# A change to a kernel

A Trainium2 kernel in raw Bass. Each change is traced through the code before it is run; then its result is given, and at the end why.

## The inputs

From the reference program:

~~~python
kernel_name = 'mk_adaln_d1_jaxref_r8_dee7d3'
~~~

The reference program's inputs, by name, type and shape:

~~~text
L0_attn_hidden_states: float32 [16, 256, 256]
L0_attn_wq_a: float32 [192, 256]
L0_attn_q_norm_w: float32 [192]
L0_attn_wq_b: float32 [3072, 192]
L0_attn_wkv_a: float32 [128, 256]
L0_attn_kv_norm_w: float32 [64]
L0_attn_wkv_b: float32 [4096, 64]
L0_attn_wo: float32 [256, 2048]
L0_ffn_router_weight: float32 [256]
L0_ffn_router_bias: float32 [1]
L0_ffn_w1: float32 [256, 1024]
L0_ffn_b1: float32 [1024]
L0_ffn_w2: float32 [1024, 256]
L0_ffn_b2: float32 [256]
L0_c: float32 [16, 256]
L0_wmod: float32 [256, 1536]
~~~

## The kernel

This version passes the check below. Parts that the changes do not touch are left out, as marked.

~~~python
from contextlib import ExitStack
import numpy as np
import concourse.bass as bass
from concourse import mybir
F32 = mybir.dt.float32
F32R = mybir.dt.float32r
ACT = mybir.ActivationFunctionType
ALU = mybir.AluOpType
P = 128
B, S, D = 16, 256, 256
NH, QL, KL, DR, DN, DV = 16, 192, 64, 64, 128, 128
DFF = 1024
NT = S // P
KD = D // P
NP = NH // 2
NG = NP // 4
WA = QL + KL + DR
KW1 = QL - P
SCORE = 3 * P
NF = DFF // P
SCALE = float(DN + DR) ** -0.5
# ... lines 22 to 29 stand in the diff
                w1, b1, w2, b2, c, wmod, ident_in, mask_in, rope_rows, rope_tokens, out):
    mod_rows = nc.dram_tensor("mod_rows", (B, 4 * D), F32, kind="Internal").ap()
    with ExitStack() as ctx:
        def sb(name, shape, dt=F32, own=ctx):
            return own.enter_context(nc.sbuf_tensor(name, shape, dt))
        def sem(name):
            return ctx.enter_context(nc.semaphore(name))
        banks = ctx.enter_context(nc.psum_tensor("bank", [P, 8, 512], F32))
        bank = [banks[:, i, :] for i in range(8)]
        x_sb = sb("x_sb", [P, B * NT * D])
        ident = sb("ident", [P, P])
        mod_t = sb("mod_t", [P, 4 * B])
# ... lines 42 to 61 left out
        qn_t0 = sb("qn_t0", [P, B * S])
        qn_t1 = sb("qn_t1", [P, B * S])
# ... lines 64 to 90 left out
        a_ctx = ExitStack()
# ... lines 92 to 97 left out
        key_t = sb("key_t", [P, B * S], F32, a_ctx)
        lat = sb("lat", [P, B * NT * KL], F32, a_ctx)
        late = B // 2 * S
# ... lines 101 to 134 stand in the diff
        scored = sb("scored", [P, 2, 2, SCORE], F32, a_ctx)
        row_min = sb("row_min", [P, 2, 4], F32, a_ctx)
# ... lines 137 to 143 stand in the diff
        a_ctx.close()
        w1_nat = qn_t0[:, 0:KD * DFF]
# ... lines 146 to 157 left out
        ld_small = sem("ld_small")
        ld_first = sem("ld_first")
# ... lines 160 to 165 left out
        ld_rope = sem("ld_rope")
        ld_x = [sem(f"ld_x{n}") for n in range(len(GROUPS))]
        mod_stored = sem("mod_stored")
# ... lines 169 to 174 left out
        s_wa_t = sem("s_wa_t")
        s_wa_sb = sem("s_wa_sb")
        s_modt = sem("s_modt")
        mod_t_done = sem("mod_t_done")
        s_mod = sem("s_mod")
        s_mod_sb = sem("s_mod_sb")
        mod_out_done = sem("mod_out_done")
        s_wo_t = sem("s_wo_t")
        s_wo_sb = sem("s_wo_sb")
        s_wout = sem("s_wout")
        s_wout_hi = sem("s_wout_hi")
        s_wout_free = sem("s_wout_free")
        s_wq = sem("s_wq")
        s_wq_hi = sem("s_wq_hi")
        s_wq_lo = sem("s_wq_lo")
# ... lines 190 to 198 left out
        p_norm = sem("p_norm")
        p_tq = sem("p_tq")
        p_tk = sem("p_tk")
        p_kq = sem("p_kq")
        p_kk = sem("p_kk")
# ... lines 204 to 219 left out
        a_pv = sem("a_pv")
        a_ohi = sem("a_ohi")
        a_olo = sem("a_olo")
        a_out = sem("a_out")
        a_gated = sem("a_gated")
        gated_free = sem("gated_free")
# ... lines 226 to 252 left out
        def leave(eng, own):
            eng.sem_inc(left[own], 1)
        def enter(eng, own, n):
            for e, s in left.items():
                if e != own:
                    eng.wait_ge(s, n)
# ... lines 259 to 261 left out
            return w[:, 2 * g * D:2 * g * D + 2 * D]
# ... lines 263 to 277 stand in the diff
            mod_in = wmod.rearrange("(k p) n -> p k n", p=P)
# ... lines 279 to 300 stand in the diff
            sp.dma_start(b2_row[:, :], b2.rearrange("(a n) -> a n", a=1).broadcast_to([P, D])).then_inc(ld_ffn_small, 16)
            sp.dma_start(rw_row[:, :], router_w.rearrange("(a n) -> a n", a=1).broadcast_to([P, D])).then_inc(ld_ffn_small, 16)
            sp.dma_start(rb_col[:, 0:1], router_b.rearrange("(a n) -> a n", a=1).broadcast_to([P, 1])).then_inc(ld_ffn_small, 16)
            sp.wait_ge(s_wq, NP)
            sp.dma_start(wmod_late, mod_in[:, :, 2 * D:6 * D]).then_inc(ld_mod_late, 16)
# ... lines 306 to 317 stand in the diff
            sp.dma_start(gate_a[:, :], mod_rows[0:1, 0:D].broadcast_to([P, D])).then_inc(gate_loaded, 16)
            with sp.Fori(1, B) as b:
                sp.wait_ge(a_gated, b)
                sp.dma_start(gate_a[:, :], mod_rows[bass.ds(b, 1), 0:D].broadcast_to([P, D])).then_inc(gate_loaded, 16)
            leave(sp, "sync")
            sp.wait_ge(q_split, 2 * B)
            sp.dma_start(w1_nat.rearrange("p (k n) -> p k n", k=KD), w1.rearrange("(k p) n -> p k n", p=P)).then_inc(ld_ffn[0], 16)
            sp.dma_start(w2_nat.rearrange("p (k n) -> p k n", k=NF), w2.rearrange("(k p) n -> p k n", p=P)).then_inc(ld_ffn[1], 16)
            def next_h(b, slot):
                sp.wait_ge(f_h2, b + 1)
                load_h(b + 2, slot)
            def next_g(b, slot):
                sp.wait_ge(f_gated, b + 1)
                load_g(b + 2, slot)
            def store(b, slot):
                sp.wait_ge(f_done, b + 1)
# ... lines 334 to 346 left out
            for slot in range(2):
                sp.wait_ge(stored[slot], 16 * (B // 2))
        @block.tensor
        def _(pe):
# ... lines 351 to 356 left out
            def later(b, n):
                return not isinstance(b, int) or b >= n
            pe.wait_ge(ld_ident, 16)
            pe.wait_ge(ld_c, 16)
# ... lines 361 to 372 stand in the diff
                for k in range(KD):
# ... lines 374 to 379 stand in the diff
                    pe.wait_ge(exp_c, 1)
# ... lines 381 to 388 left out
            def project_x(n, t):
                pe.wait_ge(p_hsb, n + 1)
                if n < 2:
                    pe.wait_ge(s_wa_sb, KD)
                else:
                    pe.wait_ge(p_rows, n - 1)
                for k in range(KD):
                    c0 = k * S + t * P
                    last = mm(bank[2 + 2 * (n % 2) + t][:, 0:WA], h_t[:, n % 2, c0:c0 + P], wa_t[:, k * WA:k * WA + WA],
                              start=(k == 0), stop=(k == KD - 1))
# ... lines 399 to 428 stand in the diff
                    h, t = 2 * n + j // 2, j % 2
                    last = nc.tensor.transpose(to[:, j * P:j * P + P], wo_nat[t][:, h * P:h * P + P], ident[:, :])
                last.then_inc(s_wo_t, 1)
            def head_queries(n, to):
                pe.wait_ge(ld_heads, 16 * 9)
                pe.wait_ge(kv_scaled, n + 1)
                if n == 0:
                    pe.wait_ge(mod_t_done, 1)
# ... lines 437 to 443 left out
                nc.tensor.transpose(to[0:KW1, 3 * P:4 * P], wqp_nat[:, n, P:QL], ident[:, :]).then_inc(s_wq, 1)
            def head_outputs(n, to):
# ... lines 446 to 449 left out
                last.then_inc(s_wout, 1)
            def absorb(b, place):
                n, kind, to = absorbed(b, place)
                if kind == 0:
                    turn_wo(n, to)
                if kind == 1:
                    head_queries(n, to)
                if kind == 2:
                    head_outputs(n, to)
            def modulation(n):
                pe.wait_ge(ld_mod_late, 16)
                if n == 0:
                    pe.wait_ge(s_wout_free, NP)
                else:
                    pe.wait_ge(s_mod_sb, n)
                for k in range(KD):
# ... lines 466 to 494 stand in the diff
                if later(b, 1) or p >= 1:
# ... lines 496 to 530 left out
            def weigh(b, g):
                n2 = NG * b + g
                if g == 0:
# ... lines 534 to 539 stand in the diff
                    for k, (c0, n) in enumerate(((0, S), (S, P))):
                        for j in range(2):
                            last = mm(bank[5 + i // 2][64 * j:64 * j + 64, (i % 2) * S + S - n:(i % 2) * S + S], lat_now[:, k * KL:k * KL + KL],
                                      pt[:, i, j, c0:c0 + n], start=(i % 2 == 0 and k == 0), stop=(k == NT - 1), skip_group_check=True)
                last.then_inc(a_pv, 1)
# ... lines 545 to 552 stand in the diff
                        last = three(bank[7][:, t * D:t * D + D], (o_hi[:, i * S + t * P:i * S + t * P + P], o_lo[:, i * S + t * P:i * S + t * P + P]),
                                     (wout_hi[:, w], wout_lo[:, w]), g == 0 and half == 0 and i == 0 and t == 0,
# ... lines 555 to 593 left out
            def up_first(g):
# ... lines 595 to 602 stand in the diff
            attention(B - 1, last=True)
# ... lines 604 to 643 left out
        def _(dve):
            v = nc.vector
            step = [0]
            carried = [0]
            def link(ins):
                step[0] += 1
                ins.then_inc(vec_step, 1)
                dve.wait_ge(vec_step, step[0])
# ... lines 652 to 654 left out
            dve.wait_ge(exp_c, 1)
# ... lines 656 to 666 stand in the diff
                v.tensor_tensor(tok_gap[:, c], even[:, :, 1], odd[:, :, 1], ALU.subtract)
                link(v.tensor_tensor(tok_m2[:, c], even[:, :, 2], odd[:, :, 2], ALU.add))
# ... lines 669 to 673 left out
            def shift(i):
                c = slice(*GROUPS[i])
                dve.wait_ge(rstd_done, i + 1)
                link(v.scalar_tensor_tensor(out=tok_shift[:, c], in0=tok_mean[:, c], scalar=-0.5, in1=tok_rstd[:, c],
                                            op0=ALU.mult, op1=ALU.mult))
            def normed(n):
                if n >= 2:
                    dve.wait_ge(p_ht, n - 1)
                for t in range(NT):
                    g = n * NT + t
                    last = v.tensor_scalar(xhat[:, n % 2, t * D:t * D + D], x_sb[:, g * D:g * D + D],
                                           tok_rstd[:, g:g + 1], tok_shift[:, g:g + 1], ALU.mult, ALU.add)
                last.then_inc(p_xhat, 1)
            def rows(n):
                s = n % 2
                dve.wait_ge(p_rms, n + 1)
                if n == 0:
                    dve.wait_ge(ld_small, 48)
                if n >= 2:
                    dve.wait_ge(p_tk, n - 1)
                src = banks[:, 2 + 2 * s:4 + 2 * s, :]
# ... lines 695 to 699 left out
                v.tensor_tensor(keys[:, s, :, 0:KL], src[:, :, QL:QL + KL], r[:, :, 1:2].broadcast_to([P, NT, KL]), ALU.mult)
                v.tensor_tensor(kr_cos[:, s, :, :], src[:, :, r0:r2], rope_tok[:, :, 0:DR], ALU.mult)
# ... lines 702 to 707 stand in the diff
                    dve.wait_ge(s_wq_hi, n + 1)
                    w = slice(n * 256, n * 256 + 256)
                    v.scalar_tensor_tensor(out=wq_lo0[:, w], in0=src[:, 0:256], scalar=qw[:, 0:1], in1=wq_hi0[:, w].bitcast(F32),
                                           op0=ALU.mult, op1=ALU.subtract)
                    v.scalar_tensor_tensor(out=wq_hl1[KW1:P, w], in0=src[0:KW1, 256:512], scalar=qw[0:KW1, 1:2],
                                           in1=wq_hl1[0:KW1, w].bitcast(F32), op0=ALU.mult, op1=ALU.subtract).then_inc(s_wq_lo, 1)
                if kind == 2:
                    dve.wait_ge(s_wout_hi, n + 1)
                    w = slice(n * D, n * D + D)
                    v.tensor_tensor(wout_lo[:, w], src[:, 0:D], wout_hi[:, w].bitcast(F32), ALU.subtract).then_inc(s_wout_free, 1)
# ... lines 718 to 724 stand in the diff
                    v.tensor_scalar(gate_sign[:, 0, n * D:n * D + D], g, 0.0, 2.0, ALU.is_ge, ALU.mult)
# ... lines 726 to 766 stand in the diff
                                     (q_lo1[0:KW1, :], qn_t1[0:KW1, bass.ds(b * S, S)], q_hi1[0:KW1, :]))[part]
                v.tensor_tensor(to, full, rounded.bitcast(F32), ALU.subtract).then_inc(q_split, 1)
# ... lines 769 to 780 left out
            def rotate(b, p):
                u = NP * b + p
                dve.wait_ge(a_qgen, u + 1)
                if not isinstance(b, int) or u >= 2:
                    dve.wait_ge(a_query, u - 1)
                src = bank[0][:, S:2 * S]
                v.tensor_tensor(pe_cos[:, p % 2, :], src, rope[:, 0:S], ALU.mult)
                v.stream_shuffle(pe_rot[:, p % 2, :], src, SWAP16).then_inc(a_rot, 1)
# ... lines 789 to 815 left out
            def attention(b, first=False, last=False):
                for p in range(NP):
# ... lines 818 to 841 left out
                        gate(b - 1, 0)
# ... lines 843 to 849 stand in the diff
            def variance(b):
                if isinstance(b, int) and b == B - 1:
                    dve.wait_ge(gated_free, B + 1)
# ... lines 853 to 880 left out
            def split_h(b):
                dve.wait_ge(f_hhi, b + 1)
                v.tensor_tensor(h2_lo[:, :], bank[0 if isinstance(b, int) and b == 0 else 6][:, :], h2_hi[:, :].bitcast(F32), ALU.subtract).then_inc(f_hsplit, 1)
            def split_act(b, g):
                dve.wait_ge(f_act, (NF // 2) * b + g + 1)
# ... lines 886 to 895 stand in the diff
            attention(B - 1, last=True)
# ... lines 897 to 948 left out
            dve.wait_ge(f_w, NF)
# ... lines 950 to 956 stand in the diff
            dve.wait_ge(f_rout, 1)
# ... lines 958 to 968 left out
        def _(act):
            a = nc.scalar.activation
            act.dma_start(c_nat[:, :], c).then_inc(ld_c, 16)
            act.dma_start(rope_tok[:, :, :], rope_tokens.rearrange("(t p) n -> p t n", p=P)).then_inc(ld_small, 16)
            act.dma_start(qw[:, 0:1], q_norm_w[0:P].rearrange("(p a) -> p a", a=1)).then_inc(ld_small, 16)
            act.dma_start(qw[0:KW1, 1:2], q_norm_w[P:QL].rearrange("(p a) -> p a", a=1)).then_inc(ld_small, 16)
            act.wait_ge(s_c_t, 1)
            a(exp_t[:, :], bank[0][:, 0:KD * B], ACT.Exp, scale=-1.0).then_inc(exp_c, 1)
            for k in range(KD):
                act.wait_ge(s_wa_t, k + 1)
                a(wa_t[:, k * WA:k * WA + WA], bank[1 + k][:, 0:WA], ACT.Copy).then_inc(s_wa_sb, 1)
            def modulated(n):
                act.wait_ge(p_ht, n + 1)
                if n == 0:
                    act.wait_ge(mod_t_done, 1)
                if n >= 2:
                    act.wait_ge(p_proj, 2 * (n - 1))
                for k in range(KD):
                    last = a(h_t[:, n % 2, k * S:k * S + S], bank[0][:, k * S:k * S + S], ACT.Identity,
                             bias=mod_t[:, k * B + n:k * B + n + 1], scale=mod_t[:, (2 + k) * B + n:(2 + k) * B + n + 1])
                last.then_inc(p_hsb, 1)
            def squares(n, t):
# ... lines 991 to 996 left out
                src = bank[2 + 2 * s + t]
                a(sq_junk[:, t, 0:QL], src[:, 0:QL], ACT.Square, scale=float(QL) ** -0.5, accum_out=sumsq[:, s, 2 * t:2 * t + 1])
                a(sq_junk[:, t, QL:QL + KL], src[:, QL:QL + KL], ACT.Square, scale=float(KL) ** -0.5,
                  accum_out=sumsq[:, s, 2 * t + 1:2 * t + 2]).then_inc(p_sq, 1)
            def keep_q(n):
# ... lines 1002 to 1017 stand in the diff
                    act.wait_ge(s_wo_t, n + 1)
                    if n >= 2:
                        act.wait_ge(s_wout, n - 1)
                    a(wo_t[:, n % 2, :], src[:, :], ACT.Copy).then_inc(s_wo_sb, 1)
                if kind == 1:
                    act.wait_ge(s_wq, n + 1)
                    w = slice(n * 256, n * 256 + 256)
                    a(wq_hi0[:, w], src[:, 0:256], ACT.Copy, scale=qw[:, 0:1])
                    a(wq_hl1[0:KW1, w], src[0:KW1, 256:512], ACT.Copy, scale=qw[0:KW1, 1:2]).then_inc(s_wq_hi, 1)
# ... lines 1027 to 1056 stand in the diff
                    last = a(q_hi0[:, :], qn_t0[:, src], ACT.Copy)
                else:
                    a(q_hi1[0:KW1, :], qn_t1[0:KW1, src], ACT.Copy)
                    last = a(q_hi1[KW1:P, :], qn_t1[0:KW1, src], ACT.Copy)
                last.then_inc(q_hi_done, 1)
# ... lines 1062 to 1067 stand in the diff
                u = NP * b + p
                act.wait_ge(a_rot, u + 1)
                if not isinstance(b, int) or u >= 2:
                    act.wait_ge(a_score, 2 * (u - 1))
                src = bank[0]
                a(query[0:64, p % 2, 0:S], src[0:64, 0:S], ACT.Copy)
                a(query[64:128, p % 2, S:2 * S], src[64:128, 0:S], ACT.Copy).then_inc(a_latq, 1)
# ... lines 1075 to 1085 left out
            def keep_pt(b, p):
# ... lines 1087 to 1090 left out
                a(pt[:, p % 4, 1, :], bank[4][:, 0:SCORE], ACT.Copy).then_inc(a_pt[1], 1)
# ... lines 1092 to 1097 stand in the diff
                act.wait_ge(a_pv, n2 + 1)
                if not isinstance(b, int) or n2 >= 1 or half:
                    act.wait_ge(a_out, 2 * n2 + half)
                a(o_hi[:, :], bank[5 + half][:, :], ACT.Copy).then_inc(a_ohi, 1)
            def before(b, p, lag):
                return (b, p - lag) if p >= lag else (b - 1, p - lag + NP)
            def group(b, p, lag):
# ... lines 1105 to 1129 left out
            def round_h(b, first=False):
# ... lines 1131 to 1133 left out
                a(h2_hi[:, :], bank[0 if first else 6][:, :], ACT.Copy).then_inc(f_hhi, 1)
            def high_w(n):
                g = n % (NF // 2)
                if n < NF // 2:
# ... lines 1138 to 1149 stand in the diff
            attention(B - 1, last=True)
# ... lines 1151 to 1172 left out
            def router(b, slot):
                act.wait_ge(f_rout, b + 1)
                if not isinstance(b, int) or b >= 2:
                    act.wait_ge(f_mixed, b - 1)
# ... lines 1177 to 1183 stand in the diff
                for slot in range(2):
# ... lines 1185 to 1189 left out
        def _(pool):
            g = nc.gpsimd
            step = [0]
            def link(ins):
                step[0] += 1
                ins.then_inc(pool_step, 1)
                pool.wait_ge(pool_step, step[0])
            pool.dma_start(kw_row[:, :], kv_norm_w.rearrange("(a n) -> a n", a=1).broadcast_to([P, KL])).then_inc(ld_kwr, 16)
            g.memset(half_neg[:, :], -0.5)
            link(g.memset(rms_eps[:, :], RMS_EPS))
            def token_rstd(i):
                c = slice(*GROUPS[i])
                pool.wait_ge(var_done, i + 1)
                g.tensor_tensor(tok_rstd[:, c], tok_var[:, c], half_neg[:, c], ALU.pow).then_inc(rstd_done, 1)
            def scale_kv(n):
                if n == 0:
                    pool.wait_ge(ld_kwr, 16)
                    pool.wait_ge(ld_kv, 16)
                part = wkv_nat[:, 4 * n:4 * n + 4, :]
                g.tensor_tensor(part, part, kw_row[:, :].rearrange("p (a c) -> p a c", a=1).broadcast_to([P, 4, KL]),
                                ALU.mult).then_inc(kv_scaled, 1)
            def rms(n):
                s = n % 2
                pool.wait_ge(p_sq, 2 * n + 2)
                link(g.tensor_tensor(rms_var[:, s, :], sumsq[:, s, :], rms_eps[:, :], ALU.add))
                if n >= 2:
                    pool.wait_ge(p_rows, n - 1)
                g.tensor_tensor(rms_r[:, s, :], rms_var[:, s, :], half_neg[:, 0:2 * NT], ALU.pow).then_inc(p_rms, 1)
            def finish_keys(n):
                s = n % 2
                pool.wait_ge(p_rows, n + 1)
                g.tensor_copy(lat[:, n * NT * KL:n * NT * KL + NT * KL].rearrange("p (t c) -> p t c", t=NT), keys[:, s, :, 0:KL])
                for t in range(NT):
                    def runs(a):
                        return a.rearrange("p (h g j) -> p h g j", h=2, g=2)
# ... lines 1225 to 1248 stand in the diff
                g.tensor_tensor(pe_rot[:, p % 2, :], pe_rot[:, p % 2, :], rope[:, S:2 * S], ALU.mult).then_inc(pool_step, 1)
                pool.wait_ge(pool_step, 2 * u + base_u + 1)
                pool.wait_ge(a_latq, u + 1)
                g.tensor_tensor(query[0:64, p % 2, S:2 * S], pe_rot[0:64, p % 2, :], pe_cos[0:64, p % 2, :], ALU.add).then_inc(pool_step, 1)
                pool.wait_ge(pool_step, 2 * u + base_u + 2)
                g.tensor_tensor(query[64:128, p % 2, 0:S], pe_rot[64:128, p % 2, :], pe_cos[64:128, p % 2, :], ALU.add).then_inc(a_query, 1)
                pool.wait_ge(a_query, u + 1)
            def normalise(b, p):
# ... lines 1257 to 1259 left out
                for t, (c0, n) in enumerate(((0, P), (P, S))):
                    part = probs[:, p % 2, :, c0:c0 + n]
# ... lines 1262 to 1280 left out
            def add_out(b):
                pool.wait_ge(a_gated, b + 1)
                rows = x_sb[:, bass.ds(b * NT * D, NT * D)]
                g.tensor_tensor(rows, rows, gated[:, :], ALU.add).then_inc(gated_free, 1)
                pool.wait_ge(gated_free, b + 2)
            def attention(b, first=False, last=False):
                for p in range(NP):
# ... lines 1288 to 1299 left out
                    if last and p == 4:
# ... lines 1301 to 1307 stand in the diff
            attention(B - 1, last=True)
# ... lines 1309 to 1332 left out
            scale_rows(1, 1, 1)
# ... lines 1334 to 1340 stand in the diff
            two_steps(B // 2 - 2)
# ... lines 1342 to 1346 left out
def shape_constants():
# ... lines 1348 to 1353 left out
    rows = np.stack([np.concatenate([cos[:, d], sin[:, d] if half else -sin[:, d]]) for half, d in row])
# ... lines 1355 to 1371 left out
~~~

## The check

Each version is built for the chip and then run in the instruction-level simulator with its race detector on. The run must end, and the outputs must be finite and agree with the reference within bounds. A version can fail by a data race, a semaphore race, a deadlock, NaN or inf, wrong values, a read of memory that it has not written, or a refusal by the build. The simulator fills memory that was never written with NaN and refuses most reads of bytes that still belong to an earlier tile.

## Change 1, to the kernel above

~~~diff
--- before.py
+++ after.py
@@ -22,8 +22,8 @@
 LN_EPS, RMS_EPS = 1e-5, 1e-6
 MASKED = -3.0e38
 SWAP16 = [(i + 16) % 32 for i in range(32)]
-GROUPS = [(0, 4), (4, 8), (8, 16), (16, 24), (24, 32)]
-FIRST, EACH = 3, 4
+GROUPS = [(0, 2), (2, 4), (4, 8), (8, 16), (16, 24), (24, 32)]
+FIRST, EACH = 4, 4
 DONE = FIRST + 3 * NP // EACH
 RUNS = [(half, g) for g in range(2) for half in range(2)]
 def adaln_layer(nc, x, wq_a, q_norm_w, wq_b, wkv_a, kv_norm_w, wkv_b, wo, router_w, router_b,
@@ -101,34 +101,37 @@
         wo_nat = (qn_t0[:, late:], qn_t1[:, late:])
         wkv_nat = key_t[:, late:].rearrange("p (h c) -> p h c", c=KL)
         wmod_late = wqn_nat[:, :, :].rearrange("p h r -> p (h r)")[:, 0:KD * 4 * D].rearrange("p (k n) -> p k n", k=KD)
-        s_ctx = ExitStack()
-        wa_t = sb("wa_t", [P, KD * WA], F32, s_ctx)
-        wqa_nat = sb("wqa_nat", [P, 2, D], F32, s_ctx)
-        wkva_nat = sb("wkva_nat", [P, D], F32, s_ctx)
-        wmod_nat = sb("wmod_nat", [P, KD, 2 * D], F32, s_ctx)
-        qw = sb("qw", [P, 2], F32, s_ctx)
-        kw_row = sb("kw_row", [P, KL], F32, s_ctx)
-        wo_t = sb("wo_t", [P, 2, 2 * D], F32, s_ctx)
-        mod_nat = sb("mod_nat", [B, 4 * D], F32, s_ctx)
-        gate_sign = sb("gate_sign", [B, 2, 2 * D], F32, s_ctx)
-        gate_abs = sb("gate_abs", [B, 2 * D], F32, s_ctx)
-        mod_out = sb("mod_out", [B, 4 * D], F32, s_ctx)
-        xhat = sb("xhat", [P, 2, NT * D], F32, s_ctx)
-        h_t = sb("h_t", [P, 2, KD * S], F32, s_ctx)
-        sq_junk = sb("sq_junk", [P, NT, QL + KL], F32, s_ctx)
-        sumsq = sb("sumsq", [P, 2, 2 * NT], F32, s_ctx)
-        rms_var = sb("rms_var", [P, 2, 2 * NT], F32, s_ctx)
-        rms_r = sb("rms_r", [P, 2, 2 * NT], F32, s_ctx)
-        qn = sb("qn", [P, 2, NT * QL], F32, s_ctx)
-        keys = sb("keys", [P, 2, NT, P], F32, s_ctx)
-        kr_cos = sb("kr_cos", [P, 2, NT, DR], F32, s_ctx)
-        kr_sin = sb("kr_sin", [P, 2, NT, DR], F32, s_ctx)
-        s_ctx.close()
         q_hi0 = sb("q_hi0", [P, S], F32R, a_ctx)
         q_lo0 = sb("q_lo0", [P, S], F32R, a_ctx)
         q_hi1 = sb("q_hi1", [P, S], F32R, a_ctx)
         q_lo1 = sb("q_lo1", [P, S], F32R, a_ctx)
         key_sw = sb("key_sw", [P, 2 * S], F32, a_ctx)
+        s_ctx = ExitStack()
+        qn = sb("qn", [P, 2, NT * QL], F32, s_ctx)
+        keys = sb("keys", [P, 2, NT, P], F32, s_ctx)
+        kr_cos = sb("kr_cos", [P, 2, NT, DR], F32, s_ctx)
+        kr_sin = sb("kr_sin", [P, 2, NT, DR], F32, s_ctx)
+        sq_junk = sb("sq_junk", [P, NT, QL + KL], F32, s_ctx)
+        sumsq = sb("sumsq", [P, 2, 2 * NT], F32, s_ctx)
+        rms_var = sb("rms_var", [P, 2, 2 * NT], F32, s_ctx)
+        rms_r = sb("rms_r", [P, 2, 2 * NT], F32, s_ctx)
+        wa_t = sb("wa_t", [P, KD * WA], F32, s_ctx)
+        qw = sb("qw", [P, 2], F32, s_ctx)
+        kw_row = sb("kw_row", [P, KL], F32, s_ctx)
+        wo_t = sb("wo_t", [P, 2, 2 * D], F32, s_ctx)
+        xhat = sb("xhat", [P, 2, NT * D], F32, s_ctx)
+        h_t = sb("h_t", [P, 2, KD * S], F32, s_ctx)
+        e_ctx = ExitStack()
+        wqa_nat = sb("wqa_nat", [P, 2, D], F32, e_ctx)
+        wkva_nat = sb("wkva_nat", [P, D], F32, e_ctx)
+        wmod_nat = sb("wmod_nat", [P, KD, 2 * D], F32, e_ctx)
+        e_ctx.close()
+        mod_nat = sb("mod_nat", [B, 4 * D], F32, s_ctx)
+        gate_sign = sb("gate_sign", [B, 2, 2 * D], F32, s_ctx)
+        gate_abs = sb("gate_abs", [B, 2 * D], F32, s_ctx)
+        mod_out = sb("mod_out", [B, 4 * D], F32, s_ctx)
+        s_ctx.close()
+        pt = sb("pt", [P, 4, 2, SCORE], F32, a_ctx)
         query = sb("query", [P, 2, 2 * S], F32, a_ctx)
         pe_cos = sb("pe_cos", [P, 2, S], F32, a_ctx)
         pe_rot = sb("pe_rot", [P, 2, S], F32, a_ctx)
@@ -137,7 +140,6 @@
         probs = sb("probs", [P, 2, 2, SCORE], F32, a_ctx)
         row_sum = sb("row_sum", [P, 2, 4], F32, a_ctx)
         row_inv = sb("row_inv", [P, 2, 4], F32, a_ctx)
-        pt = sb("pt", [P, 4, 2, SCORE], F32, a_ctx)
         lat_now = sb("lat_now", [P, NT * KL], F32, a_ctx)
         o_hi = sb("o_hi", [P, 2 * S], F32R, a_ctx)
         o_lo = sb("o_lo", [P, 2 * S], F32R, a_ctx)
@@ -263,15 +265,14 @@
         def absorbed(b, place):
             k = (b - FIRST) * EACH + place
             return (k // 3, k % 3, bank[6 + k % 2]) if FIRST <= b < DONE else (0, None, None)
+        def key_bank(n):
+            return bank[1 if FIRST <= n + 1 < DONE else 6]
         def last_batches(b, n):
             return isinstance(b, int) and b + n >= B
         block = ctx.enter_context(nc.Block())
         @block.sync
         def _(sp):
             sp.dma_start(ident[:, :], ident_in).then_inc(ld_ident, 16)
-            sp.dma_start(wqa_nat[:, 0, :], wq_a[0:P, :]).then_inc(ld_first, 16)
-            sp.dma_start(wqa_nat[0:KW1, 1, :], wq_a[P:QL, :]).then_inc(ld_first, 16)
-            sp.dma_start(wkva_nat[:, :], wkv_a).then_inc(ld_first, 16)
             x_rows = x.rearrange("b (t p) d -> p (b t) d", p=P)
             out_rows = out.rearrange("b (t p) d -> p (b t) d", p=P)
             x_tiles = x_sb[:, :].rearrange("p (n d) -> p n d", d=D)
@@ -279,22 +280,25 @@
             def load_x(i):
                 n0, n1 = GROUPS[i]
                 sp.dma_start(x_tiles[:, n0:n1, :], x_rows[:, n0:n1, :]).then_inc(ld_x[i], 16)
+            load_x(0)
             sp.dma_start(wmod_nat[:, :, :], mod_in[:, :, 0:2 * D]).then_inc(ld_mod, 16)
-            load_x(0)
-            load_x(1)
+            sp.dma_start(wqa_nat[:, 0, :], wq_a[0:P, :]).then_inc(ld_first, 16)
+            sp.dma_start(wqa_nat[0:KW1, 1, :], wq_a[P:QL, :]).then_inc(ld_first, 16)
+            sp.dma_start(wkva_nat[:, :], wkv_a).then_inc(ld_first, 16)
+            for i in range(1, 4):
+                load_x(i)
             heads = wq_b.rearrange("(h d) r -> d h r", d=DN + DR)
             for t in range(NT):
                 sp.dma_start(wo_nat[t], wo[t * P:t * P + P, :]).then_inc(ld_wo, 16)
             sp.dma_start(wkv_nat, wkv_b.rearrange("(h d) c -> d h c", d=P)).then_inc(ld_kv, 16)
-            load_x(2)
             sp.dma_start(wqn_nat[:, :, :], heads[0:DN, :, :]).then_inc(ld_heads, 16)
             by_pair = wq_b.rearrange("(g t d) r -> d t g r", t=2, d=DN + DR)
             for place, head in enumerate((1, 0)):
                 for n, (half, g) in enumerate(RUNS):
                     row, d = place * DR + n * 16, DN + half * 32 + g * 16
                     sp.dma_start(wqp_nat[row:row + 16, :, :], by_pair[d:d + 16, head, :, :]).then_inc(ld_heads, 16)
-            load_x(3)
             load_x(4)
+            load_x(5)
             sp.dma_start(mask_pad[:, :], mask_in).then_inc(ld_rope, 16)
             sp.dma_start(rope[:, :], rope_rows).then_inc(ld_rope, 16)
             sp.dma_start(b1_col[:, :], b1).then_inc(ld_ffn_small, 16)
@@ -306,12 +310,10 @@
             sp.wait_ge(mod_out_done, 1)
             sp.dma_start(mod_rows, mod_out[:, :]).then_inc(mod_stored, 16)
             sp.wait_ge(mod_stored, 16)
-            leave(sp, "sync")
             def load_h(b, slot):
                 sp.dma_start(mod_h[:, slot, :], mod_rows[bass.ds(b, 1), D:3 * D].broadcast_to([P, 2 * D])).then_inc(ld_modh[slot], 16)
             def load_g(b, slot):
                 sp.dma_start(mod_g[:, slot, :], mod_rows[bass.ds(b, 1), 3 * D:4 * D].broadcast_to([P, D])).then_inc(ld_modg[slot], 16)
-            enter(sp, "sync", 1)
             for slot in range(2):
                 load_h(slot, slot)
                 load_g(slot, slot)
@@ -361,12 +363,6 @@
             for k in range(KD):
                 last = nc.tensor.transpose(bank[0][:, k * B:k * B + B], c_nat[:, k * P:k * P + P], ident[0:B, 0:B])
             last.then_inc(s_c_t, 1)
-            pe.wait_ge(ld_first, 48)
-            for k in range(KD):
-                cols = slice(k * P, k * P + P)
-                nc.tensor.transpose(bank[1 + k][:, 0:P], wqa_nat[:, 0, cols], ident[:, :])
-                nc.tensor.transpose(bank[1 + k][:, P:QL], wqa_nat[0:KW1, 1, cols], ident[0:KW1, 0:KW1])
-                nc.tensor.transpose(bank[1 + k][:, QL:WA], wkva_nat[:, cols], ident[:, :]).then_inc(s_wa_t, 1)
             pe.wait_ge(silu_done, 1)
             pe.wait_ge(ld_mod, 16)
             for n in range(4):
@@ -374,6 +370,12 @@
                     last = mm(bank[7][:, n * B:n * B + B], wmod_nat[:, k, n * P:n * P + P], silu_t[:, k * B:k * B + B],
                               start=(k == 0), stop=(k == KD - 1))
             last.then_inc(s_modt, 1)
+            pe.wait_ge(ld_first, 48)
+            for k in range(KD):
+                cols = slice(k * P, k * P + P)
+                nc.tensor.transpose(bank[1 + k][:, 0:P], wqa_nat[:, 0, cols], ident[:, :])
+                nc.tensor.transpose(bank[1 + k][:, P:QL], wqa_nat[0:KW1, 1, cols], ident[0:KW1, 0:KW1])
+                nc.tensor.transpose(bank[1 + k][:, QL:WA], wkva_nat[:, cols], ident[:, :]).then_inc(s_wa_t, 1)
             def turn_x(n):
                 pe.wait_ge(p_xhat, n + 1)
                 if n == 0:
@@ -399,30 +401,34 @@
                 last.then_inc(p_proj, 1)
             def turn_q(n):
                 pe.wait_ge(p_rows, n + 1)
+                to = bank[7 if n >= B - 3 else 1]
                 if n == 0:
                     pe.wait_ge(s_wa_sb, KD)
-                elif n <= DONE - 1:
-                    pe.wait_ge(p_kk, n)
+                elif n == B - 3:
+                    pe.wait_ge(s_mod_sb, 2)
                 else:
                     pe.wait_ge(p_kq, n)
+                    if FIRST <= n < DONE:
+                        pe.wait_ge(p_kk, n)
                 for t in range(NT):
-                    nc.tensor.transpose(bank[1][:, t * P:t * P + P], qn[:, n % 2, t * P:t * P + P], ident[:, :])
-                nc.tensor.transpose(bank[1][:, S:S + P], qn[:, n % 2, S:NT * QL], ident[:, :]).then_inc(p_tq, 1)
+                    nc.tensor.transpose(to[:, t * P:t * P + P], qn[:, n % 2, t * P:t * P + P], ident[:, :])
+                nc.tensor.transpose(to[:, S:S + P], qn[:, n % 2, S:NT * QL], ident[:, :]).then_inc(p_tq, 1)
             def turn_k(n):
                 pe.wait_ge(p_norm, n + 1)
-                if n < DONE - 1:
+                if FIRST <= n + 1 < DONE:
                     pe.wait_ge(p_kq, n + 1)
                 else:
-                    pe.wait_ge(s_wq_lo, NP)
-                    pe.wait_ge(p_kk, n)
-                to = bank[1 if n < DONE - 1 else 6]
+                    if n >= 1:
+                        pe.wait_ge(p_kk, n)
+                    if n + 1 == DONE:
+                        pe.wait_ge(s_wq_lo, NP)
                 for t in range(NT):
-                    last = nc.tensor.transpose(to[:, t * P:t * P + P], keys[:, n % 2, t, :], ident[:, :])
+                    last = nc.tensor.transpose(key_bank(n)[:, t * P:t * P + P], keys[:, n % 2, t, :], ident[:, :])
                 last.then_inc(p_tk, 1)
             def turn_wo(n, to):
                 pe.wait_ge(ld_wo, 32)
                 if n == 0:
-                    pe.wait_ge(mod_t_done, 1)
+                    pe.wait_ge(p_kk, FIRST - 1)
                 else:
                     pe.wait_ge(s_wq_lo, n)
                 for j in range(4):
@@ -466,29 +472,6 @@
                     last = mm(bank[7][0:B, :], silu_t[:, k * B:k * B + B], wmod_late[:, k, n * 512:n * 512 + 512],
                               start=(k == 0), stop=(k == KD - 1))
                 last.then_inc(s_mod, 1)
-            turn_x(0)
-            project_x(0, 0)
-            turn_x(1)
-            project_x(0, 1)
-            for b in range(B + 1):
-                if b + 1 < B:
-                    project_x(b + 1, 0)
-                absorb(b, 0)
-                if b + 2 < B:
-                    turn_x(b + 2)
-                absorb(b, 1)
-                if b + 1 < B:
-                    project_x(b + 1, 1)
-                absorb(b, 2)
-                if b >= 1:
-                    turn_q(b - 1)
-                absorb(b, 3)
-                if b >= 1:
-                    turn_k(b - 1)
-                if b in (DONE + 2, DONE + 4):
-                    modulation((b - DONE - 2) // 2)
-            leave(pe, "tensor")
-            enter(pe, "tensor", 1)
             def queries(b, p):
                 if p == 0:
                     pe.wait_ge(q_hi_done, 2 * (b + 1))
@@ -534,6 +517,8 @@
                     pe.wait_ge(lat_ready, b + 1)
                 if later(b, 1) or g >= 1:
                     pe.wait_ge(a_olo, 2 * n2)
+                else:
+                    pe.wait_ge(p_kk, B)
                 for i in range(4):
                     for j in range(2):
                         pe.wait_ge(a_pt[j], 4 * n2 + i + 1)
@@ -545,8 +530,11 @@
             def project(b, g, half, pairs):
                 n2 = NG * b + g
                 pe.wait_ge(a_olo, 2 * n2 + half + 1)
-                if g == 0 and half == 0 and later(b, 1):
-                    pe.wait_ge(a_gated, b)
+                if g == 0 and half == 0:
+                    if later(b, 1):
+                        pe.wait_ge(a_gated, b)
+                    else:
+                        pe.wait_ge(p_kq, B)
                 for i in pairs:
                     w = slice((4 * g + 2 * half + i) * D, (4 * g + 2 * half + i) * D + D)
                     for t in range(NT):
@@ -595,8 +583,31 @@
                 pe.wait_ge(f_hsplit, 1)
                 pe.wait_ge(f_w, g + 1)
                 up_part(0, g)
-            queries(0, 0)
-            queries(0, 1)
+            turn_x(0)
+            project_x(0, 0)
+            turn_x(1)
+            project_x(0, 1)
+            for b in range(B + 1):
+                if b + 1 < B:
+                    project_x(b + 1, 0)
+                absorb(b, 0)
+                if b + 2 < B:
+                    turn_x(b + 2)
+                absorb(b, 1)
+                if b == B - 2:
+                    queries(0, 0)
+                if b + 1 < B:
+                    project_x(b + 1, 1)
+                absorb(b, 2)
+                if b >= 1:
+                    turn_q(b - 1)
+                absorb(b, 3)
+                if b >= 1:
+                    turn_k(b - 1)
+                if b in (DONE + 1, DONE + 2):
+                    modulation(b - DONE - 1)
+                if b == B - 1:
+                    queries(0, 1)
             attention(0, first=True)
             with pe.Fori(1, B - 1) as b:
                 attention(b)
@@ -656,11 +667,16 @@
             link(v.tensor_scalar_add(one_t[:, :], exp_t[:, :], 1.0))
             link(v.reciprocal(sig_t[:, :], one_t[:, :]))
             v.tensor_tensor(silu_t[:, :], bank[0][:, 0:KD * B], sig_t[:, :], ALU.mult).then_inc(silu_done, 1)
-            def statistics(i):
+            def statistics(i, part=0, parts=1):
                 dve.wait_ge(ld_x[i], 16)
-                for n in range(*GROUPS[i]):
+                n0, n1 = GROUPS[i]
+                size = (n1 - n0) // parts
+                for n in range(n0 + part * size, n0 + part * size + size):
                     last = v.bn_stats(bn_raw[:, n, :], x_sb[:, n * D:n * D + D])
-                link(last)
+                if part == parts - 1:
+                    link(last)
+                    moments(i)
+            def moments(i):
                 c = slice(*GROUPS[i])
                 even, odd = bn_raw[:, c, 0:3], bn_raw[:, c, 3:6]
                 v.tensor_tensor(tok_mean[:, c], even[:, :, 1], odd[:, :, 1], ALU.add)
@@ -702,6 +718,12 @@
                 v.tensor_tensor(kr_sin[:, s, :, 0:DR // 2], src[:, :, r1:r2], rope_tok[:, :, DR:DR + DR // 2], ALU.mult)
                 v.tensor_tensor(kr_sin[:, s, :, DR // 2:DR], src[:, :, r0:r1], rope_tok[:, :, DR + DR // 2:2 * DR],
                                 ALU.mult).then_inc(p_rows, 1)
+            def keep_k(n):
+                dve.wait_ge(p_tk, n + 1)
+                if n == B // 2:
+                    dve.wait_ge(s_wout, NP)
+                    dve.wait_ge(s_wq, NP)
+                v.tensor_copy(key_t[:, n * S:n * S + S], key_bank(n)[:, 0:S]).then_inc(p_kk, 1)
             def absorb(b, place):
                 n, kind, src = absorbed(b, place)
                 if kind == 1:
@@ -718,7 +740,7 @@
             def modulation(n):
                 dve.wait_ge(s_mod, n + 1)
                 v.tensor_copy(mod_nat[:, n * 512:n * 512 + 512], bank[7][0:B, :]).then_inc(s_mod_sb, 1)
-            def gates():
+            def gate_sizes():
                 dve.wait_ge(s_mod_sb, 2)
                 for n, part in enumerate((0, 3)):
                     g = mod_nat[:, part * D:part * D + D]
@@ -726,41 +748,13 @@
                     last = v.scalar_tensor_tensor(out=gate_sign[:, 1, n * D:n * D + D], in0=g, scalar=-1.0, in1=g,
                                                   op0=ALU.mult, op1=ALU.max)
                 link(last)
+            def gates():
                 link(v.tensor_scalar_max(gate_abs[:, :], gate_sign[:, 1, :], 0.25))
                 for n, part in enumerate((0, 3)):
                     v.scalar_tensor_tensor(out=mod_out[:, part * D:part * D + D], in0=gate_sign[:, 0, n * D:n * D + D],
                                            scalar=-1.0, in1=gate_abs[:, n * D:n * D + D], op0=ALU.add, op1=ALU.mult)
                 v.tensor_scalar_add(mod_out[:, D:2 * D], mod_nat[:, 2 * D:3 * D], 1.0)
                 v.tensor_copy(mod_out[:, 2 * D:3 * D], mod_nat[:, D:2 * D]).then_inc(mod_out_done, 1)
-            statistics(0)
-            dve.wait_ge(s_modt, 1)
-            v.tensor_copy(mod_t[:, 0:2 * B], bank[7][:, 0:2 * B])
-            v.tensor_scalar_add(mod_t[:, 2 * B:4 * B], bank[7][:, 2 * B:4 * B], 1.0).then_inc(mod_t_done, 1)
-            shift(0)
-            normed(0)
-            normed(1)
-            statistics(1)
-            shift(1)
-            normed(2)
-            for b in range(B):
-                rows(b)
-                absorb(b, 0)
-                absorb(b, 1)
-                if b in (1, 5, 9):
-                    shift(2 + b // 4)
-                if b + 3 < B:
-                    normed(b + 3)
-                absorb(b, 2)
-                absorb(b, 3)
-                if b in (0, 3, 7):
-                    statistics(2 + (b + 1) // 4)
-                if b in (DONE + 2, DONE + 4):
-                    modulation((b - DONE - 2) // 2)
-                if b == DONE + 4:
-                    gates()
-            leave(dve, "vector")
-            enter(dve, "vector", 1)
-            dve.wait_ge(ld_rope, 32)
             def split_q(b, part):
                 dve.wait_ge(q_hi_done, 2 * b + part + 1)
                 to, full, rounded = ((q_lo0[:, :], qn_t0[:, bass.ds(b * S, S)], q_hi0[:, :]),
@@ -843,7 +837,6 @@
                     if p == 5 and not last:
                         split_q(b + 1, 0)
                         split_q(b + 1, 1)
-            base = step[0]
             def chain(b, n, ins):
                 ins.then_inc(vec_step, 1)
                 dve.wait_ge(vec_step, 2 * b + base + n)
@@ -886,10 +879,51 @@
                 a = slice(g * 512, g * 512 + 512)
                 v.tensor_tensor(act_lo[:, a], act_full[:, a], act_hi[:, a].bitcast(F32), ALU.subtract).then_inc(f_lo, 1)
             v.memset(q_lo1[KW1:P, :].bitcast(F32), 0.0)
-            for part in range(2):
-                split_q(0, part)
-            rotate(0, 0)
+            statistics(0)
+            dve.wait_ge(s_modt, 1)
+            v.tensor_copy(mod_t[:, 0:2 * B], bank[7][:, 0:2 * B])
+            v.tensor_scalar_add(mod_t[:, 2 * B:4 * B], bank[7][:, 2 * B:4 * B], 1.0).then_inc(mod_t_done, 1)
+            shift(0)
+            normed(0)
+            statistics(1)
+            shift(1)
+            normed(1)
+            statistics(2)
+            shift(2)
+            normed(2)
+            for b in range(B):
+                if b == B - 1:
+                    dve.wait_ge(ld_rope, 32)
+                    rotate(0, 0)
+                rows(b)
+                if b >= 2:
+                    keep_k(b - 2)
+                absorb(b, 0)
+                absorb(b, 1)
+                if b in (1, 5, 9):
+                    shift(3 + b // 4)
+                if b + 3 < B:
+                    normed(b + 3)
+                absorb(b, 2)
+                absorb(b, 3)
+                if b == 0:
+                    statistics(3)
+                if b in (2, 3):
+                    statistics(4, b - 2, 2)
+                if b in (6, 7):
+                    statistics(5, b - 6, 2)
+                    split_q(0, b - 6)
+                if b in (DONE + 2, DONE + 3):
+                    modulation(b - DONE - 2)
+                if b == DONE + 3:
+                    gate_sizes()
+                if b == DONE + 4:
+                    gates()
+            keep_k(B - 2)
             rotate(0, 1)
+            keep_k(B - 1)
+            dve.wait_ge(mod_out_done, 1)
+            base = step[0]
             attention(0, first=True)
             with dve.Fori(1, B - 1) as b:
                 attention(b)
@@ -950,7 +984,7 @@
             products(0)
             for t in range(NT):
                 gate(B - 1, t)
-            enter(dve, "vector", 2)
+            enter(dve, "vector", 1)
             dve.wait_ge(ld_ffn_small, 16 * 4)
             v.tensor_scalar(rb_col[:, 1:2], rb_col[:, 0:1], 0.5, None, ALU.mult)
             score(0, 0)
@@ -1002,16 +1036,11 @@
                 act.wait_ge(p_tq, n + 1)
                 if n == B // 2:
                     act.wait_ge(s_wo_t, NP)
-                a(qn_t0[:, n * S:n * S + S], bank[1][:, 0:S], ACT.Copy)
+                src = bank[7 if n >= B - 3 else 1]
+                a(qn_t0[:, n * S:n * S + S], src[:, 0:S], ACT.Copy)
                 for t in range(NT):
-                    last = a(qn_t1[0:KW1, n * S + t * P:n * S + t * P + P], bank[1][t * KW1:t * KW1 + KW1, S:S + P], ACT.Copy)
+                    last = a(qn_t1[0:KW1, n * S + t * P:n * S + t * P + P], src[t * KW1:t * KW1 + KW1, S:S + P], ACT.Copy)
                 last.then_inc(p_kq, 1)
-            def keep_k(n):
-                act.wait_ge(p_tk, n + 1)
-                if n == B // 2:
-                    act.wait_ge(s_wout, NP)
-                    act.wait_ge(s_wq, NP)
-                a(key_t[:, n * S:n * S + S], bank[1 if n < DONE - 1 else 6][:, 0:S], ACT.Copy).then_inc(p_kk, 1)
             def absorb(b, place):
                 n, kind, src = absorbed(b, place)
                 if kind == 0:
@@ -1027,30 +1056,10 @@
                 if kind == 2:
                     act.wait_ge(s_wout, n + 1)
                     a(wout_hi[:, n * D:n * D + D], src[:, 0:D], ACT.Copy).then_inc(s_wout_hi, 1)
-            modulated(0)
-            squares(0, 0)
-            modulated(1)
-            squares(0, 1)
-            act.wait_ge(ld_small, 48)
-            for b in range(B + 1):
-                if b + 1 < B:
-                    squares(b + 1, 0)
-                absorb(b, 0)
-                if b + 2 < B:
-                    modulated(b + 2)
-                absorb(b, 1)
-                if b + 1 < B:
-                    squares(b + 1, 1)
-                absorb(b, 2)
-                if b >= 1:
-                    keep_q(b - 1)
-                absorb(b, 3)
-                if b >= 1:
-                    keep_k(b - 1)
-            leave(act, "scalar")
-            enter(act, "scalar", 1)
             def round_q(b, part):
                 src = bass.ds(b * S, S)
+                if isinstance(b, int) and b == 0:
+                    act.wait_ge(p_kq, 1)
                 if part == 0:
                     if not isinstance(b, int) or b >= 1:
                         act.wait_ge(a_qgen, NP * b)
@@ -1062,6 +1071,8 @@
             def swap_key(b, half):
                 if half == 0 and (not isinstance(b, int) or b >= 2):
                     act.wait_ge(a_score, 2 * NP * (b - 1))
+                if isinstance(b, int) and b == 0:
+                    act.wait_ge(p_kk, 1)
                 own, other = slice(half * 64, half * 64 + 64), slice(64 - half * 64, P - half * 64)
                 a(key_sw[own, bass.ds((b % 2) * S, S)], key_t[other, bass.ds(b * S, S)], ACT.Copy).then_inc(k_swapped, 1)
             def latent_rows(b, p):
@@ -1092,6 +1103,8 @@
             def keep_latent(b):
                 if not isinstance(b, int) or b >= 1:
                     act.wait_ge(a_pv, NG * b)
+                else:
+                    act.wait_ge(p_norm, 1)
                 a(lat_now[:, :], lat[:, bass.ds(b * NT * KL, NT * KL)], ACT.Copy).then_inc(lat_ready, 1)
             def round_o(b, g, half):
                 n2 = NG * b + g
@@ -1138,12 +1151,31 @@
                     a(w1_part(w1_hi[:, :], g), w1_part(w1_nat, g), ACT.Copy).then_inc(f_hi_w, 1)
                 else:
                     a(w2_part(w2_hi[:, :], g), w2_part(w2_nat, g), ACT.Copy).then_inc(f_hi_w, 1)
+            modulated(0)
+            squares(0, 0)
+            modulated(1)
+            squares(0, 1)
+            act.wait_ge(ld_small, 48)
+            for b in range(B + 1):
+                if b + 1 < B:
+                    squares(b + 1, 0)
+                absorb(b, 0)
+                if b + 2 < B:
+                    modulated(b + 2)
+                absorb(b, 1)
+                if b + 1 < B:
+                    squares(b + 1, 1)
+                absorb(b, 2)
+                if b == B - 1:
+                    latent_rows(0, 0)
+                if b >= 1:
+                    keep_q(b - 1)
+                absorb(b, 3)
+                if b in (5, 6):
+                    round_q(0, b - 5)
+                if b in (7, 8):
+                    swap_key(0, b - 7)
             keep_latent(0)
-            for part in range(2):
-                round_q(0, part)
-            for half in range(2):
-                swap_key(0, half)
-            latent_rows(0, 0)
             attention(0, first=True)
             with act.Fori(1, B - 1) as b:
                 attention(b)
@@ -1177,7 +1209,7 @@
                 a(rout_t[:, slot, :], rout[:, slot, :], ACT.Tanh, bias=rb_col[:, 1:2], scale=0.5).then_inc(f_tanh, 1)
             gelus(0, True)
             round_h(1)
-            enter(act, "scalar", 2)
+            enter(act, "scalar", 1)
             router(0, 0)
             router(1, 1)
             with act.Fori(0, (B - 2) // 2) as i:
@@ -1225,24 +1257,7 @@
                     dst = keys[:, s, t, KL:P].rearrange("p (g h j) -> p h g j", g=2, h=2)
                     last = g.tensor_tensor(dst, runs(kr_cos[:, s, t, :]), runs(kr_sin[:, s, t, :]), ALU.add)
                 last.then_inc(p_norm, 1)
-            token_rstd(0)
-            token_rstd(1)
-            rms(0)
-            for b in range(B):
-                finish_keys(b)
-                if b + 1 < B:
-                    rms(b + 1)
-                if b in (0, 3, 7):
-                    token_rstd(2 + (b + 1) // 4)
-                if FIRST - 2 <= b < FIRST - 2 + NP // 2:
-                    for n in range(2):
-                        scale_kv(2 * (b - FIRST + 2) + n)
-            pool.wait_ge(p_norm, B)
-            leave(pool, "gpsimd")
-            enter(pool, "gpsimd", 1)
-            pool.wait_ge(ld_rope, 32)
-            pool.sem_inc(gated_free, 1)
-            base_u = step[0]
+            base_u = B + 1
             def finish_rope(b, p):
                 u = NP * b + p
                 pool.wait_ge(a_rot, u + 1)
@@ -1301,7 +1316,23 @@
                         shift_rows(0, 0)
                     if last and p == 6:
                         rstd(1)
-            finish_rope(0, 0)
+            pool.sem_inc(gated_free, 1)
+            token_rstd(0)
+            token_rstd(1)
+            token_rstd(2)
+            rms(0)
+            for b in range(B):
+                finish_keys(b)
+                if b + 1 < B:
+                    rms(b + 1)
+                if b == B - 2:
+                    pool.wait_ge(ld_rope, 32)
+                    finish_rope(0, 0)
+                if b in (0, 3, 7):
+                    token_rstd(3 + (b + 1) // 4)
+                if FIRST - 2 <= b < FIRST - 2 + NP // 2:
+                    for n in range(2):
+                        scale_kv(2 * (b - FIRST + 2) + n)
             attention(0, first=True)
             with pool.Fori(1, B - 1) as b:
                 attention(b)
@@ -1334,7 +1365,7 @@
             shift_rows(1, 1)
             ahead(2, 0, 2)
             add_out(B - 1)
-            enter(pool, "gpsimd", 2)
+            enter(pool, "gpsimd", 1)
             two_steps(0)
             with pool.Fori(1, B // 2 - 2) as i:
                 two_steps(i)
~~~

### Trace

1. The diff, in order.
 - Constants: `GROUPS` has six entries, `FIRST` = 4, so `DONE` = 4 + 24/4 = 10.
 - SBUF: `q_hi0`…`key_sw` move ahead of `s_ctx`; `s_ctx` is reordered, with an inner `e_ctx`; `pt` becomes the first `a_ctx` tensor over the freed space.
 - `key_bank(n)`: bank 1 for n = 3..8, otherwise bank 6.
 - Sync: loads reordered; `leave(sp)` and `enter(sp, "sync", 1)` around the `mod_rows` loads removed.
 - Tensor: modulation matmuls come before the `wa` transposes; `turn_q` uses bank 7 for n ≥ 13; `turn_k`/`turn_wo` waits change; `queries(0,0)` and `queries(0,1)` move inside the setup loop; new waits in `weigh` and `project`.
 - Vector: `keep_k` moves here from Scalar; statistics in parts; `rotate(0,0)`, `split_q(0,·)` inside the loop; a wait on `mod_out_done`.
 - Scalar: `round_q`, `swap_key`, `latent_rows(0,0)` inside the loop.
 - Pool: `base_u = B + 1`, `finish_rope(0,0)` at b = 14. The later `enter(…, 2)` becomes `enter(…, 1)`.

2. Statistics. `statistics(3)` at b=0 feeds `shift(3)` at b=1 before `normed(4)` (tiles 8, 9). Group 4 finishes at b=3, `token_rstd(4)` is at Pool b=3, `shift(4)` at b=5 before `normed(8)` (tile 16). Group 5: b=7, then b=9 before `normed(12)` (tile 24). All in time.

3. Does bank 1/6/7 reuse collide? `turn_k(0..2)` use bank 6; `turn_wo(0)` at b=4 waits `p_kk` ≥ 3, so `keep_k(2)` has read it. `turn_k(3)` on bank 1 waits `p_kq` ≥ 4; `turn_q(4)` waits `p_kk` ≥ 4. `turn_k(9)` returns to bank 6 after `s_wq_lo` ≥ 8, and the last absorb on bank 6 is k = 22, kind 1, n = 7. `turn_q(13)` on bank 7 waits `s_mod_sb` ≥ 2. `weigh(0,0)` waits `p_kk` ≥ 16 and `project` `p_kq` ≥ 16, covering the last reads of banks 6 and 7. Banks 2 to 5 are free because `turn_q(15)` waited `p_rows` ≥ 16. No collision.

4. Does bank 0 collide when `queries(0,0)` moves to b=14? `project_x(15,0)` just before waits `p_hsb` ≥ 16, so `modulated(15)` has finished reading bank 0. Closed.

5. Is there a cycle near b = 14, 15? Vector b=15 starts with `rotate(0,0)`, needing `a_qgen` 1 from PE b=14, which needs only `p_rows` 14 and `q_hi_done`/`q_split` from b ≤ 7. Scalar b=15 needs `a_rot` 1. Pool b=14 issues `rms(15)` before `finish_rope(0,0)`, so `rows(15)` gets `p_rms` 16. PE b=15 `turn_k(14)` needs `keep_k(13)`, right after `rows(15)`. `turn_k(15)` needs `keep_k(14)`, placed before `rotate(0,1)`. No cycle in the printed waits. `modulation(1)` on PE b=12 waits `s_mod_sb` 1 from Vector b=12, whose `rows(12)` needs `p_tk` 11 from PE b=11. Closed.

6. Pool counter: one link for `rms_eps` plus 16 for `rms` makes 17 = `B + 1`, and all 17 precede `finish_rope(0,0)`. It agrees.

7. The barrier removed from all engines was also what separated `s_ctx` bytes from later `a_ctx` bytes. Offsets from the start of `s_ctx`, bytes per partition: `qn` 0, `keys` 3072, `kr_cos` 5120, `kr_sin` 6144, `sq_junk` 7168, three 32-byte tensors from 9216, `wa_t` 9312, `qw` 11872, `kw_row` 11880, `wo_t` 12136, `xhat` 16232, `h_t` 20328, `mod_nat` 24424, `gate_sign` 28520, `gate_abs` 32616, `mod_out` 34664 to 38760. Padding of `qw` would shift the latter ones by 24 bytes only.
 After the close: `pt` 0, `query` 12288, `pe_cos` 16384, `pe_rot` 18432, `scored` 20480, `row_min` 26624, `probs` 26656, `row_sum` 32800, `row_inv` 32832, `lat_now` 32864, `o_hi` 33376, `o_lo` 35424 to 37472.

8. Early writers. `rotate(0,0)` overwrites `xhat`: it follows `a_qgen` 1, and PE issued `turn_x(15)` at b=13; the Trainium skill says matmuls complete in program order. `rotate(0,1)` touches the start of `h_t` slot 0, last read by `project_x(14,·)`, earlier still. `query` over `wo_t`: absorbs end at b=9. `pt` over `qn`/`keys`: transposes of probabilities follow `turn_k(15)`. Closed.

9. `scored` and `probs` over `mod_nat` and `gate_sign`: read by Vector only, and `dve.wait_ge(mod_out_done, 1)` precedes attention. `lat_now` over `gate_abs`: Scalar has passed `p_tq` 16, hence `p_rows` 16, which Vector issues after `gates()` at b=14. Closed.

10. Does anything keep `o_hi` (33376 to 35424) and `o_lo` (35424 to 37472) off `mod_out` (34664 to 38760) while it is read? The reader is a DMA: `sp.wait_ge(mod_out_done, 1)`, then `sp.dma_start(mod_rows, mod_out[:, :]).then_inc(mod_stored, 16)`. Only SP waits `mod_stored`. Formerly `leave(sp, "sync")` followed that wait and every engine's `enter(…, 1)` needed it; those lines are gone.
 The writer is `round_o(0,0,0)`: `act.wait_ge(a_pv, 1)`, then `a(o_hi[:, :], …)`; for n2 = 0, half = 0 it has no other wait. `a_pv` comes from `weigh(0,0)`, waiting `lat_ready`, `p_kk`, `a_pt`: PE, Scalar, Vector, Pool. The new `mod_out_done` wait orders only the write of `mod_out`, not the DMA's read. The Trainium skill states that only the full completion semaphore shows a DMA has finished.

11. Could another SP increment close step 10? After `mod_stored`, SP raises `ld_modh`, `ld_modg`, `gate_loaded`, then `left["sync"]` after its loop. `gate_loaded` serves the gating of a batch's output, which comes after `project` has read `o_hi`; `modh`/`modg` belong to the FFN part; `enter(…, 1)` comes after all attention. Parts of `attention` are left out, but none of these is naturally consumed before the first `round_o`. In time the DMA would probably finish first, so values would likely be right; the order is nevertheless not enforced.

12. Forecast. Banks, counters and waits close, and no read of unwritten memory appears. One fault stands: the DMA read of `mod_out` and the Scalar write of `o_hi` (then Vector's of `o_lo`) share bytes on partitions 0 to 15 with nothing printed ordering them. A race detector working by order would report it. The remaining doubt is an omitted wait in the attention lines or a different placement of the tensors.

Verdict before the run: it fails with a data race (chance of passing: 30 in 100).

### Result

The version failed with a data race.

~~~text
RaceCondition: Single-core race (core 0)
WRITE(o_hi) without proper synchronization with prior op READ(mod_out) that updates mod_stored to 16, but this WRITE only waited on mod_stored >= 0. The prior op is SDMA packets on HWDGE queue of SP (qSPDynamicHW) engines 0,1,2,3,4,5,6,7,8,9,10,11,12,13,14,15 (#29 on engine 0).
Prior Instruction I-84 :  SP DMACopy wait:S[mod_out_done]>=1 out=[dt.float32@mod_rows_set:[[1024, 16], [1, 1024]]] in=[dt.float32@mod_out_set:[[1024, 16], [1, 1024]]] queue=qSPDynamicHW mode=Copy oob_is_err=True cce_op=AluOpType.bypass single_packet=False ant_dge_precooked=True  update:S[mod_stored]+=16
Current Instruction I-4240 : ACT Activation wait:S[a_pv]>=1 out=[dt.float32r@o_hi_set:[[512, 128], [1, 512]]] in=[dt.float32@bank_set+2560:[[4096, 128], [1, 512]], 0, 1, 0] func=ActivationFunctionType.Copy  update:S[a_ohi]++1
~~~

## Trying a fix

Step 10 found it: I-84 is SP's read of `mod_out`, raising `mod_stored` to 16; I-4240 is `round_o`'s write of `o_hi`, behind only `a_pv` >= 1. Scalar, the first writer, must wait for `mod_stored` 16; `o_lo` likely follows through `a_ohi`.

~~~diff
--- before.py
+++ after.py
@@ -1177,4 +1177,5 @@
                     swap_key(0, b - 7)
             keep_latent(0)
+            act.wait_ge(mod_stored, 16)
             attention(0, first=True)
             with act.Fori(1, B - 1) as b:
~~~

The wait puts every Scalar write in attention after the full completion of the `mod_rows` store. `mod_stored` is raised once, by 16, and the store needs only `mod_out_done` from Vector at b = 14 and earlier loads, so no cycle appears. No bytes or counters change. The remaining risk is a second fault behind the first, in the left-out attention lines or in another overlap the removed barrier once covered. Chance of passing: 80 in 100.

The patched version passed the check.

The run confirms that Scalar's wait on `mod_stored` closes the race; not run on a chip. It cures with more order than needed: attention writes clear of `mod_out` also wait, whereas on the printed lines a wait just before `round_o`'s first write would suffice. "must wait" is too strong: a wait by PE before the first `a_pv` would also serve. The `o_lo` claim guesses at left-out lines.

## Why change 1 failed

The Trainium skill's DMA page decides it: only the full completion count shows that a DMA has finished, so a signal that its source was written does not free that source. Before the change, SP's `leave` after its own wait, and every engine's `enter(…, 1)` ahead of attention, carried that completion to all later writers.

On a chip the hazard is real: a late DMA would store attention output as modulation rows. The setup tail and first pairs lie between, so it is improbable; not run.

The trace in hindsight. Step 10 decided it, and step 7's offsets hold on recounting. Step 5 is false in "which needs only `p_rows` 14 and `q_hi_done`/`q_split`": PE reaches `queries(0,0)` after `project_x(15,0)`, which waits `p_hsb` ≥ 16, as step 4 itself says. The finding of no cycle stands: the patched version, which adds only one wait, ends. Step 8's "earlier still" is false for `project_x(14, 1)`, which PE issues at b = 13 after `turn_x(15)`; it still precedes `queries(0,0)` at b = 14, so that overlap stays closed. Step 11 rested on attention lines left out and guessed that nothing there closed the gap; the message confirms it for `o_hi`. Step 12's `o_lo` hazard is not reported. In the patched version Scalar's wait precedes the first `a_ohi`, so it is likely ordered as well.

To carry over. When a change removes a barrier and lets a new tensor take a closed one's bytes, list every DMA that reads the old tensor and check that the new writer is ordered after that DMA's completion semaphore, not merely after the one that announced its source was written.
